# A change to a kernel

A Trainium2 kernel in Tile for eight cores. Each change is traced through the code before it is run; then its result is given, and at the end why.

## The inputs

From the reference program:

~~~python
kernel_name = 'mk_adaln_d1_jaxref_r8_900f2b'
~~~

The reference program's inputs, by name, type and shape, before any split over the cores:

~~~text
L0_attn_x: bfloat16 [8, 512, 128]
L0_attn_W_in: bfloat16 [384, 128]
L0_attn_W_zxbcdt: bfloat16 [772, 128]
L0_attn_conv_w: bfloat16 [512, 4]
L0_attn_conv_b: bfloat16 [512]
L0_attn_dt_bias: bfloat16 [4]
L0_attn_A_log: bfloat16 [4]
L0_attn_D_param: bfloat16 [4]
L0_attn_norm_pre_w: bfloat16 [128]
L0_attn_norm_gated_w: bfloat16 [256]
L0_attn_W_out: bfloat16 [128, 256]
L0_ffn_w_router: bfloat16 [128, 8]
L0_ffn_w1: bfloat16 [8, 128, 512]
L0_ffn_b1: bfloat16 [8, 512]
L0_ffn_w2: bfloat16 [8, 512, 128]
L0_ffn_b2: bfloat16 [8, 128]
L0_c: bfloat16 [8, 128]
L0_wmod: bfloat16 [128, 768]
~~~

## The kernel

This version passes the check below. Lines that stand in the diff are not repeated here, as marked.

~~~python
import numpy as np
import ml_dtypes
import concourse.bass as bass
from concourse import mybir
from concourse.replica_groups import get_cc_xor_peer_info
F32 = mybir.dt.float32
BF16 = mybir.dt.bfloat16
ACT = mybir.ActivationFunctionType
ALU = mybir.AluOpType
AX = mybir.AxisListType
ET = mybir.EngineType
P = 128
T = 512
NT = 4
H = 4
NE = 8
EPS = 1e-5
LN_EXP = "natural_log_exp_and_others"
def input_shard_spec():
    core = ("core_a", "core_b", "hbm")
    return {"L0_attn_x": (core, None, None), "L0_c": (core, None)}
def _constants():
    ident = np.eye(P, dtype=np.float32)
    rot = np.zeros((P, P), np.float32)
    for o in range(P):
        rot[o ^ 4, o] = 1.0
    upper = np.triu(np.ones((P, P), np.float32))
    lower = np.tril(np.ones((P, P), np.float32), -1)
    mask = -32768.0 * lower
    consts = np.concatenate([ident, rot, upper, -upper, lower, mask], axis=1)
    inv = 1.0 / 10000.0 ** (np.arange(0, 8, 2, dtype=np.float32) / 8)
    freqs = np.arange(T, dtype=np.float32)[None, :] * inv[:, None]
    d = np.arange(P)
    cos = np.cos(freqs)[d % 4]
    sin = np.sin(freqs)[d % 4] * np.where((d % 8) < 4, -1.0, 1.0)[:, None]
    rope = np.concatenate([cos, sin], axis=1)
    return consts.astype(ml_dtypes.bfloat16), rope.astype(ml_dtypes.bfloat16)
def bc(ap, shape):
    return ap.to_broadcast(shape)
def kernel(tc, ins, outs):
    nc = tc.nc
    out = outs[0]
    consts_np, rope_np = _constants()
    consts_d = nc.inline_tensor(consts_np)
    rope_d = nc.inline_tensor(rope_np)
    V, S, G, PE, SP = nc.vector, nc.scalar, nc.gpsimd, nc.tensor, nc.sync
    A = lambda name: ins[name][:]
# ... lines 48 to 55 stand in the diff
            return ps.tile([parts, width], dtype, tag="bank", name="bank")
        def obank(dtype=F32, width=512, parts=P):
            return pso.tile([parts, width], dtype, tag="obank", name="obank")
        def sbt(shape, dtype, name):
            return sb.tile(shape, dtype, name=name)
        x_sb = sbt([P, NT, P], BF16, "x_sb")
        cst = sbt([P, 6 * P], BF16, "cst")
        c_sb = sbt([P, 1], BF16, "c_sb")
        wmod = sbt([P, 6, P], BF16, "wmod")
        wq = sbt([P, P], BF16, "wq")
        rope = sbt([P, 2, T], BF16, "rope")
        wzx = sbt([P, 6, P], BF16, "wzx")
        wdt = sbt([H, P], BF16, "wdt")
        cw4 = sbt([4, T], BF16, "cw4")
        rows = sbt([6, P], BF16, "rows")
        npw = sbt([1, P], BF16, "npw")
        row1 = sbt([1, 12], BF16, "row1")
        wout = sbt([P, 2, P], BF16, "wout")
        w1 = sbt([P, NE, 512], BF16, "w1")
        w2 = sbt([P, NE, 4, P], BF16, "w2")
# ... lines 76 to 85 stand in the diff
        SP.dma_start(out=npw[:], in_=A("L0_attn_norm_pre_w").unsqueeze(0))
        SP.dma_start(out=wzx[:], in_=A("L0_attn_W_zxbcdt")[0:768, :].rearrange("(j p) d -> p j d", p=P))
        SP.dma_start(out=wdt[:], in_=A("L0_attn_W_zxbcdt")[768:772, :])
        SP.dma_start(out=rope[:], in_=rope_d[:].rearrange("p (a t) -> p a t", a=2))
        G.dma_start(out=row1[:, 0:4], in_=A("L0_attn_dt_bias").unsqueeze(0))
        G.dma_start(out=row1[:, 4:8], in_=A("L0_attn_A_log").unsqueeze(0))
        G.dma_start(out=row1[:, 8:12], in_=A("L0_attn_D_param").unsqueeze(0))
        SP.dma_start(out=rows[0:2, :], in_=A("L0_attn_norm_gated_w").rearrange("(j p) -> j p", p=P))
        SP.dma_start(out=rows[2:6, :], in_=A("L0_attn_conv_b").rearrange("(j p) -> j p", p=P))
        SP.dma_start(out=wout[:], in_=A("L0_attn_W_out").rearrange("o (j f) -> o j f", j=2))
        SP.dma_start(out=wr[:], in_=A("L0_ffn_w_router"))
        SP.dma_start(out=b1[:], in_=A("L0_ffn_b1"))
        SP.dma_start(out=b2[:], in_=A("L0_ffn_b2"))
        for g in range(2):
            sl = slice(4 * g, 4 * g + 4)
            SP.dma_start(out=w2[:, sl], in_=A("L0_ffn_w2")[sl].rearrange("e (p c) d -> p e c d", p=P))
            SP.dma_start(out=w1[:, sl], in_=A("L0_ffn_w1")[sl].rearrange("e d h -> d e h"))
        ident, rot = cst[:, 0:P], cst[:, P:2 * P]
        upper, nupper, lower = cst[:, 2 * P:3 * P], cst[:, 3 * P:4 * P], cst[:, 4 * P:5 * P]
        mask = cst[:, 5 * P:6 * P]
        S.preload_act_table_set(LN_EXP)
        ones = sbt([P, P], BF16, "ones")
        V.memset(ones[:], 1.0)
        eps_t = sbt([P, 1], F32, "eps_t")
        V.memset(eps_t[:], EPS)
        one_t = sbt([P, 1], F32, "one_t")
        V.memset(one_t[:], 1.0)
        hp = sbt([P, 4 + T], BF16, "hp")
        G.memset(hp[:, 0:4], 0.0)
        eio = sbt([P, NE], F32, "eio")
        G.iota(eio[:], [[1, NE]], base=0, channel_multiplier=0, allow_small_or_imprecise_dtypes=True)
        def warm(n):
# ... lines 118 to 124 stand in the diff
        sc = sbt([P, 1], BF16, "sc")
        S.activation(sg[:], c_sb[:], ACT.Exp, scale=-1.0)
        V.bn_stats(st1[:, 0, :], x_sb[:, 0, :])
        V.bn_stats(st1[:, 1, :], x_sb[:, 1, :])
        V.bn_stats(st1[:, 2, :], x_sb[:, 2, :])
        V.tensor_scalar_add(sg[:], sg[:], 1.0)
        V.bn_stats(st1[:, 3, :], x_sb[:, 3, :])
        V.reciprocal(sg[:], sg[:])
        for t in range(NT):
            V.bn_aggr(mv1[:, t, :], st1[:, t, :])
        V.tensor_mul(sc[:], sg[:], c_sb[:])
# ... lines 136 to 173 stand in the diff
        S.activation(npf[:], npw_ps[:, 0:1], ACT.Copy)
        wzT_ps = bank()
        for j in range(2):
            PE.matmul(wzT_ps[:, j * P:(j + 1) * P], wzx[:, j, :], ident, start=True, stop=True)
# ... lines 178 to 187 stand in the diff
            dst = wcT[:, j].rearrange("p k d -> p (k d)")
            if on_act:
                S.activation(dst, pst[:], ACT.Copy, scale=npf[:])
# ... lines 191 to 217 stand in the diff
        for q in range(2):
            PE.matmul(prm_ps[64 * q:64 * q + 64, 14:16], ones[0:1, 0:64], row1[:, 8 + q:12:2], start=True, stop=True)
        prf = sbt([P, 16], F32, "prf")
# ... lines 221 to 226 stand in the diff
        V.tensor_tensor(dtr[:], dtr[:], bc(prf[:, 6:10].unsqueeze(1), [P, NT, H]), op=ALU.add)
        nab = sbt([P, NT, H], F32, "nab")
        V.scalar_tensor_tensor(nab[:], dtr[:], -1.0, dtr[:], op0=ALU.mult, op1=ALU.min)
        u = sbt([P, NT, H], F32, "u")
        S.activation(u[:], nab[:], ACT.Exp)
        l1p = sbt([P, NT, H], F32, "l1p")
        S.activation(l1p[:], u[:], ACT.Ln, bias=one_t[:])
        S.preload_act_table_set("silu_and_others")
        V.tensor_mul(hp[:, 4:], qT[:], rq_ps[:])
        tap_weights(0, False)
        tap_weights(1, False)
        lo_b = sbt([P, NT, H], F32, "lo_b")
        V.scalar_tensor_tensor(lo_b[:], u[:], -0.5, u[:], op0=ALU.mult, op1=ALU.mult)
        V.tensor_add(lo_b[:], lo_b[:], u[:])
        V.tensor_tensor(l1p[:], l1p[:], lo_b[:], op=ALU.max)
        V.tensor_tensor(l1p[:], l1p[:], u[:], op=ALU.min)
        dt = sbt([P, NT, H], F32, "dt")
        V.scalar_tensor_tensor(dt[:], dtr[:], 0.0, l1p[:], op0=ALU.max, op1=ALU.add)
        adt = sbt([P, NT, H], F32, "adt")
# ... lines 246 to 271 stand in the diff
        go = sbt([P, 6, P], BF16, "go")
        BT, CT = xbc[:, 2, :], xbc[:, 3, :]
        off0 = (0, 3, 5)
        def conv(j):
            cps = bank()
            for k in range(4):
                PE.matmul(cps[:], wcT[:, j, k, :], hp[:, 1 + k:1 + k + T], start=(k == 0), stop=(k == 3))
            S.activation(xbc[:, j, :], cps[:], ACT.Silu, bias=prf[:, 2 + j:3 + j])
        def zproj(j):
            zps = bank()
            PE.matmul(zps[:], wzT[:, j * P:(j + 1) * P], hp[:, 4:], start=True, stop=True)
            S.activation(gz[:, j, :], zps[:], ACT.Silu)
        def cb(c):
            g_ps = bank()
            PE.matmul(g_ps[:, 0:T - c * P], BT[:, c * P:(c + 1) * P], CT[:, c * P:], start=True, stop=True)
            V.tensor_copy(gd[:, c, :], g_ps[:, 0:P])
            if c < 3:
# ... lines 289 to 294 stand in the diff
        zproj(1)
# ... lines 296 to 317 stand in the diff
            nonlocal first
            PE.matmul(pr_ps[:, dst * H:(dst + n) * H], w, ah[:, c0:c0 + n, :].rearrange("p c h -> p (c h)"), start=first, stop=False, skip_group_check=True)
            first = False
        pair(0, lower, 0, 3)
        pair(3, lower, 0, 2)
        pair(3, ones[:], 1, 2)
# ... lines 324 to 352 stand in the diff
            PE.matmul(d3, nupper, bc(ah[:, c, :].unsqueeze(2), [P, H, P]), start=False, stop=False, skip_group_check=True)
# ... lines 354 to 440 stand in the diff
        ex = sbt([P, NT, NE], F32, "ex")
        exd = sbt([P, NT, NE], F32, "exd")
        th = sbt([P, NT, NE], F32, "th")
        den = sbt([P, NT, 1], F32, "den")
        tif = sbt([P, NT, 2], F32, "tif")
        sel = sbt([P, NT, NE], F32, "sel")
# ... lines 447 to 541 stand in the diff
~~~

## The check

Each version is built for the chip and then run in the instruction-level simulator with its race detector on. The run must end, and the outputs must be finite and agree with the reference within bounds. A version can fail by a data race, a semaphore race, a deadlock, NaN or inf, wrong values, a read of memory that it has not written, or a refusal by the build. The simulator fills memory that was never written with NaN and refuses most reads of bytes that still belong to an earlier tile. Tile gives a tile its slot at its first write; tiles of one tag take their slots in the order in which the code first writes them, while other ready work may be reordered; a deadlock over slots is found when the kernel is built. The race detector takes semaphore waits and drains, with what follows from them, as order. Queue order serves between TensorE's matmuls and transposes, except in the row-tile case below; on another engine it does not order a compute instruction's write after an earlier compute instruction's read, whatever the distance. It also counts as data races, when nothing orders them, two engines on one PSUM bank and 32-partition quadrant, reads included; two matmuls from different row tiles of one tiling mode into one bank and quadrant; and two Pool instructions in which different Q7 cores both read or both write the same 16 partitions, the cores being counted from each operand's start partition. A wait on an engine's compute instruction covers its earlier compute instructions. Most reads of SBUF or PSUM bytes last written under another tensor's name are refused, padding included.

## Change 1, to the kernel above

~~~diff
--- before.py
+++ after.py
@@ -48,8 +48,8 @@
     with (
         tc.sbuf_pool(name="sb", bufs=1) as sb,
         tc.sbuf_pool(name="work", bufs=3) as wk,
-        tc.psum_pool(name="ps", bufs=6) as ps,
-        tc.psum_pool(name="pso", bufs=2) as pso,
+        tc.psum_pool(name="ps", bufs=5) as ps,
+        tc.psum_pool(name="pso", bufs=3) as pso,
         tc.manual_schedule(engines={ET.Activation, ET.DVE, ET.PE, ET.Pool, ET.SP}),
     ):
         def bank(dtype=F32, width=512, parts=P):
@@ -76,10 +76,10 @@
         b1 = sbt([NE, 512], BF16, "b1")
         b2 = sbt([NE, P], BF16, "b2")
         wr = sbt([P, NE], BF16, "wr")
+        S.dma_start(out=cst[:], in_=consts_d[:])
         with nc.allow_non_contiguous_dma(reason="one column"):
             S.dma_start(out=c_sb[:], in_=A("L0_c").rearrange("o d -> d o"))
-        S.dma_start(out=cst[:], in_=consts_d[:])
-        SP.dma_start(out=x_sb[:], in_=A("L0_attn_x")[0].rearrange("(p k) d -> p k d", k=NT))
+        SP.dma_start(out=x_sb[:].rearrange("p (a k) d -> p a k d", a=2), in_=A("L0_attn_x")[0].rearrange("(a p k) d -> p a k d", a=2, k=2))
         SP.dma_start(out=wmod[:], in_=A("L0_wmod").rearrange("k (m d) -> k m d", m=6))
         G.dma_start(out=wq[:], in_=A("L0_attn_W_in")[0:P, :])
         G.dma_start(out=cw4[:], in_=A("L0_attn_conv_w").rearrange("(j p) k -> j (p k)", j=4))
@@ -118,7 +118,7 @@
             w_ps = bank()
             for _ in range(n):
                 PE.matmul(w_ps[:], ones[:], bc(ones[:, 0:1], [P, T]), start=True, stop=True)
-        warm(9)
+        warm(6)
         st1 = sbt([P, NT, 6], F32, "st1")
         mv1 = sbt([P, NT, 2], F32, "mv1")
         sg = sbt([P, 1], F32, "sg")
@@ -136,38 +136,38 @@
         rs1 = sbt([P, NT, 1], F32, "rs1")
         S.activation(rs1[:], mv1[:, :, 1:2], ACT.Ln, bias=eps_t[:])
         S.activation(rs1[:], rs1[:], ACT.Exp, scale=-0.5)
+        mod_ps = obank()
+        for m in range(6):
+            PE.matmul(mod_ps[:, m:m + 1], wmod[:, m, :], sc[:], start=True, stop=True)
+        PE.matmul(mod_ps[:, P:2 * P], bc(sc[:], [P, P]), wmod[:, 5, :], start=True, stop=True)
         wqT_ps = bank()
         PE.matmul(wqT_ps[:, 0:2 * P], wq[:], cst[:, 0:2 * P], start=True, stop=True)
         cw_ps = obank()
         for k in range(4):
             PE.matmul(cw_ps[:, 4 * k:4 * k + 4], cw4[:, k::4], ident[0:4, 0:4], start=True, stop=True)
-        mod_ps = obank()
-        for m in range(6):
-            PE.matmul(mod_ps[:, m:m + 1], wmod[:, m, :], sc[:], start=True, stop=True)
-        PE.matmul(mod_ps[:, P:2 * P], bc(sc[:], [P, P]), wmod[:, 5, :], start=True, stop=True)
         wqT = sbt([P, 2, P], BF16, "wqT")
         S.activation(wqT[:].rearrange("p a d -> p (a d)"), wqT_ps[:, 0:2 * P], ACT.Copy)
         convf = sbt([P, 4, 4], F32, "convf")
-        V.tensor_copy(convf[:].rearrange("p k j -> p (k j)"), cw_ps[:, 0:16])
         dtap = sbt([P, 4, 4, P], BF16, "dtap")
         wcT = sbt([P, 4, 4, P], BF16, "wcT")
-        for j in (2, 3, 0, 1):
-            G.tensor_tensor(dtap[:, j], bc(ident.unsqueeze(1), [P, 4, P]), bc(convf[:, :, j].unsqueeze(2), [P, 4, P]), op=ALU.mult)
         xn = sbt([P, NT, P], BF16, "xn")
         mod = sbt([P, 6], F32, "mod")
         scale1 = sbt([P, 2], F32, "scale1")
         hT = sbt([P, T], BF16, "hT")
-        hT4 = hT[:].rearrange("d (p k) -> d k p", k=NT)
+        hT4 = hT[:].rearrange("d (a p k) -> d a k p", a=2, k=2)
         xnTs = [bank(BF16), bank(BF16)]
         for t in range(NT):
             V.tensor_scalar(xn[:, t, :], x_sb[:, t, :], mv1[:, t, 0:1], rs1[:, t, :], op0=ALU.subtract, op1=ALU.mult)
             PE.transpose(xnTs[t // 2][:, (t % 2) * P:(t % 2 + 1) * P], xn[:, t, :], ident)
             if t == 0:
                 V.tensor_copy(mod[:], mod_ps[:, 0:6])
+                V.tensor_copy(convf[:].rearrange("p k j -> p (k j)"), cw_ps[:, 0:16])
             if t == 1:
                 V.tensor_scalar_add(scale1[:], mod[:, 1:5:3], 1.0)
-        S.activation(hT4[:, 0:2], xnTs[0][:, 0:2 * P].rearrange("d (k p) -> d k p", k=2), ACT.Identity, scale=scale1[:, 0:1], bias=mod[:, 0:1])
-        V.tensor_scalar(hT4[:, 2:4], xnTs[1][:, 0:2 * P].rearrange("d (k p) -> d k p", k=2), scale1[:, 0:1], mod[:, 0:1], op0=ALU.mult, op1=ALU.add)
+        S.activation(hT4[:, 0], xnTs[0][:, 0:2 * P].rearrange("d (k p) -> d k p", k=2), ACT.Identity, scale=scale1[:, 0:1], bias=mod[:, 0:1])
+        V.tensor_scalar(hT4[:, 1], xnTs[1][:, 0:2 * P].rearrange("d (k p) -> d k p", k=2), scale1[:, 0:1], mod[:, 0:1], op0=ALU.mult, op1=ALU.add)
+        for j in (2, 3, 0, 1):
+            G.tensor_tensor(dtap[:, j], bc(ident.unsqueeze(1), [P, 4, P]), bc(convf[:, :, j].unsqueeze(2), [P, 4, P]), op=ALU.mult)
         npw_ps = bank()
         PE.matmul(npw_ps[:, 0:1], npw[:], ones[0:1, 0:1], start=True, stop=True)
         npf = sbt([P, 1], F32, "npf")
@@ -178,10 +178,10 @@
         PE.matmul(wzT_ps[:, 2 * P:2 * P + H], wdt[:], ident[0:H, 0:H], start=True, stop=True)
         wzT = sbt([P, 2 * P + H], BF16, "wzT")
         S.activation(wzT[:], wzT_ps[:, 0:2 * P + H], ACT.Copy, scale=npf[:])
+        q2_ps = bank()
+        PE.matmul(q2_ps[:], wqT[:, 1, :], hT[:], start=True, stop=True)
         q_ps = bank()
         PE.matmul(q_ps[:], wqT[:, 0, :], hT[:], start=True, stop=True)
-        q2_ps = bank()
-        PE.matmul(q2_ps[:], wqT[:, 1, :], hT[:], start=True, stop=True)
         def tap_weights(j, on_act):
             pst = bank()
             PE.matmul(pst[:], wzx[:, 2 + j, :], dtap[:, j].rearrange("p k d -> p (k d)"), start=True, stop=True)
@@ -191,27 +191,21 @@
             else:
                 V.tensor_scalar_mul(dst, pst[:], npf[:])
         qq = sbt([P, T], BF16, "qq")
-        S.activation(qq[:], q_ps[:], ACT.Square)
+        S.activation(qq[:], q2_ps[:], ACT.Square)
         ra = sbt([P, T], BF16, "ra")
         rb = sbt([P, T], BF16, "rb")
         qT = sbt([P, T], BF16, "qT")
         V.tensor_mul(ra[:], q_ps[:], rope[:, 0, :])
         V.tensor_mul(rb[:], q2_ps[:], rope[:, 1, :])
-        tap_weights(2, True)
         dt_ps = obank()
+        rt = sbt([P, NT], F32, "rt")
+        rtb = sbt([P, NT], BF16, "rtb")
+        warm(1)
         for t in range(NT):
             PE.matmul(dt_ps[:, 16 + t:17 + t], qq[:, t * P:(t + 1) * P], ones[:, 0:1], start=True, stop=True)
-        rt = sbt([P, NT], F32, "rt")
-        rtb = sbt([P, NT], BF16, "rtb")
         S.activation(rt[:], dt_ps[:, 16:20], ACT.Ln, bias=eps_t[:], scale=1.0 / P)
         S.activation(rtb[:], rt[:], ACT.Exp, scale=-0.5)
-        rq_ps = bank()
-        for t in range(NT):
-            PE.matmul(rq_ps[:, t * P:(t + 1) * P], bc(rtb[:, t:t + 1], [P, P]), ident, start=True, stop=True)
-        for t in range(NT):
-            for i, r in enumerate((ra, rb)):
-                PE.matmul(dt_ps[:, t * H:(t + 1) * H], r[:, t * P:(t + 1) * P], wzT[:, 2 * P:2 * P + H], start=(i == 0), stop=(i == 1))
-        tap_weights(3, True)
+        tap_weights(2, True)
         prm_ps = obank()
         PE.matmul(prm_ps[:, 0:6], rows[:], ident[0:6, 0:6], start=True, stop=True)
         PE.matmul(prm_ps[:, 6:14], ones[0:1, :], row1[:, 0:8], start=True, stop=True)
@@ -221,6 +215,14 @@
         S.activation(prf[:], prm_ps[:, 0:16], ACT.Copy)
         negA = sbt([P, H], F32, "negA")
         S.activation(negA[:], prf[:, 10:14], ACT.Exp)
+        rq_ps = bank()
+        for t in range(NT):
+            PE.matmul(rq_ps[:, t * P:(t + 1) * P], bc(rtb[:, t:t + 1], [P, P]), ident, start=True, stop=True)
+        for t in range(NT):
+            for i, r in enumerate((ra, rb)):
+                PE.matmul(dt_ps[:, t * H:(t + 1) * H], r[:, t * P:(t + 1) * P], wzT[:, 2 * P:2 * P + H], start=(i == 0), stop=(i == 1))
+        tap_weights(3, True)
+        warm(3)
         V.tensor_add(qT[:], ra[:], rb[:])
         dtr = sbt([P, NT, H], F32, "dtr")
         V.tensor_tensor(dtr[:], dt_ps[:, 0:16].rearrange("p (t h) -> p t h", h=H), bc(rtb[:].unsqueeze(2), [P, NT, H]), op=ALU.mult)
@@ -246,26 +248,25 @@
         V.scalar_tensor_tensor(adt[:], dt[:], -1.0, bc(negA[:].unsqueeze(1), [P, NT, H]), op0=ALU.mult, op1=ALU.mult)
         ah = sbt([P, NT, H], BF16, "ah")
         V.tensor_scalar_max(ah[:], adt[:], -120.0)
+        gbr = sbt([P, P], F32, "gbr")
+        S.activation(gbr[:], mod_ps[:, P:2 * P], ACT.Copy)
+        def floored(dst, src, shape, name):
+            sign = sbt(shape, F32, name + "_sign")
+            mag = sbt(shape, F32, name + "_mag")
+            G.tensor_scalar(sign[:], src, 0.0, 2.0, op0=ALU.is_ge, op1=ALU.mult)
+            G.tensor_scalar(mag[:], src, -1.0, 0.25, op0=ALU.mult, op1=ALU.max)
+            G.tensor_tensor(mag[:], mag[:], src, op=ALU.max)
+            G.tensor_scalar_add(sign[:], sign[:], -1.0)
+            G.tensor_tensor(dst, sign[:], mag[:], op=ALU.mult)
         gate = sbt([P, 1], F32, "gate")
-        gsign = sbt([P, 1], F32, "gsign")
-        V.tensor_scalar(gsign[:], mod[:, 2:3], 0.0, 2.0, op0=ALU.is_ge, op1=ALU.mult)
-        V.tensor_scalar(gate[:], mod[:, 2:3], -1.0, 0.25, op0=ALU.mult, op1=ALU.max)
-        V.tensor_tensor(gate[:], gate[:], mod[:, 2:3], op=ALU.max)
-        V.scalar_tensor_tensor(gate[:], gsign[:], -1.0, gate[:], op0=ALU.add, op1=ALU.mult)
-        gbr = sbt([P, P], F32, "gbr")
-        V.tensor_copy(gbr[:], mod_ps[:, P:2 * P])
-        gbs = sbt([P, P], F32, "gbs")
         gbb = sbt([P, P], BF16, "gbb")
-        V.tensor_scalar(gbs[:], gbr[:], 0.0, 2.0, op0=ALU.is_ge, op1=ALU.mult)
-        gbm = sbt([P, P], F32, "gbm")
-        V.tensor_scalar(gbm[:], gbr[:], -1.0, 0.25, op0=ALU.mult, op1=ALU.max)
-        V.tensor_tensor(gbm[:], gbm[:], gbr[:], op=ALU.max)
-        V.scalar_tensor_tensor(gbb[:], gbs[:], -1.0, gbm[:], op0=ALU.add, op1=ALU.mult)
         dga = sbt([P, P], BF16, "dga")
-        V.tensor_scalar_mul(dga[:], ident, gate[:])
         dD = sbt([P, 2, P], BF16, "dD")
+        floored(gate[:], mod[:, 2:3], [P, 1], "ga")
+        G.tensor_scalar_mul(dga[:], ident, gate[:])
         for j in range(2):
-            V.tensor_scalar_mul(dD[:, j, :], ident, prf[:, 14 + j:15 + j])
+            G.tensor_scalar_mul(dD[:, j, :], ident, prf[:, 14 + j:15 + j])
+        floored(gbb[:], gbr[:], [P, P], "gb")
         xbc = sbt([P, 4, T], BF16, "xbc")
         gz = sbt([P, 2, T], BF16, "gz")
         gd = sbt([P, NT, P], BF16, "gd")
@@ -289,6 +290,20 @@
                 V.tensor_copy(go[:, off0[c]:off0[c] + 3 - c, :], g_ps[:, P:T - c * P].rearrange("p (a l) -> p a l", l=P))
         for j in (2, 3, 0, 1):
             conv(j)
+        woT_ps = bank()
+        for j in range(2):
+            PE.matmul(woT_ps[:, j * P:(j + 1) * P], wout[:, j, :], dga[:], start=True, stop=True)
+        woT = sbt([P, 2, P], BF16, "woT")
+        for j in range(2):
+            V.tensor_scalar_mul(woT[:, j, :], woT_ps[:, j * P:(j + 1) * P], prf[:, j:j + 1])
+        def tile_cols(t):
+            a, k = divmod(t, 2)
+            return slice(256 * a + k, 256 * a + 256, 2)
+        xr_ps = bank()
+        for t in range(NT):
+            PE.matmul(xr_ps[:, t * P:(t + 1) * P], qT[:, tile_cols(t)], dga[:], start=True, stop=True)
+        xr = sbt([P, NT, P], F32, "xr")
+        V.tensor_add(xr[:].rearrange("p t d -> p (t d)"), xr_ps[:], x_sb[:].rearrange("p t d -> p (t d)"))
         zproj(0)
         cb(0)
         cb(1)
@@ -296,22 +311,6 @@
         cb(2)
         cb(3)
         S.preload_act_table_set(LN_EXP)
-        woT_ps = bank()
-        for j in range(2):
-            PE.matmul(woT_ps[:, j * P:(j + 1) * P], wout[:, j, :], dga[:], start=True, stop=True)
-        woT = sbt([P, 2, P], BF16, "woT")
-        for j in range(2):
-            V.tensor_scalar_mul(woT[:, j, :], woT_ps[:, j * P:(j + 1) * P], prf[:, j:j + 1])
-        xr_ps = bank()
-        for t in range(NT):
-            PE.matmul(xr_ps[:, t * P:(t + 1) * P], qT[:, t::4], dga[:], start=True, stop=True)
-        xr = sbt([P, NT, P], F32, "xr")
-        V.tensor_add(xr[:].rearrange("p t d -> p (t d)"), xr_ps[:], x_sb[:].rearrange("p t d -> p (t d)"))
-        b1_ps = pso.tile([P, 4, NE], F32, tag="obank", name="b1_ps")
-        for c in range(4):
-            PE.matmul(b1_ps[:, c, :], b1[:, c::4], ident[0:NE, 0:NE], start=True, stop=True)
-        b1f = sbt([P, 4, NE], F32, "b1f")
-        V.tensor_copy(b1f[:], b1_ps[:])
         pr_ps = obank()
         first = True
         def pair(dst, w, c0, n):
@@ -324,29 +323,12 @@
         pair(5, lower, 0, 1)
         pair(5, ones[:], 1, 1)
         pair(5, ones[:], 2, 1)
+        slot = {(0, 1): 0, (1, 2): 1, (2, 3): 2, (0, 2): 3, (1, 3): 4, (0, 3): 5}
         wp = sbt([P, 6, H], F32, "wp")
         S.activation(wp[:].rearrange("p a h -> p (a h)"), pr_ps[:, 0:24], ACT.Exp)
-        xt_ps = pso.tile([P, NT, 2, P], BF16, tag="obank", name="xt_ps")
-        for j in range(2):
-            for c in range(NT):
-                PE.transpose(xt_ps[:, c, j, :], xbc[:, j, c * P:(c + 1) * P], ident)
-        xt = sbt([P, NT, H, 64], BF16, "xt")
-        V.tensor_copy(xt[:].rearrange("p c h e -> p (c h e)"), xt_ps[:].rearrange("p c j e -> p (c j e)"))
-        xd = sbt([P, NT, H, 64], BF16, "xd")
-        for eng, c0 in ((G, 0), (V, 2)):
-            eng.tensor_tensor(xd[:, c0:c0 + 2].rearrange("p c h e -> p (c h) e"), xt[:, c0:c0 + 2].rearrange("p c h e -> p (c h) e"), bc(dt[:, c0:c0 + 2].rearrange("p c h -> p (c h)").unsqueeze(2), [P, 2 * H, 64]), op=ALU.mult)
         E = sbt([P, NT, H, P], BF16, "E")
         M = sbt([P, NT, H, P], BF16, "M")
-        V.tensor_mul(wp[:, 0:3], wp[:, 0:3], dt[:, 0:3])
-        V.tensor_mul(wp[:, 3:5], wp[:, 3:5], dt[:, 0:2])
-        V.tensor_mul(wp[:, 5:6], wp[:, 5:6], dt[:, 0:1])
-        xw = sbt([P, 6, H, 64], BF16, "xw")
-        def scaled(eng, a, n):
-            eng.tensor_tensor(xw[:, a:a + n].rearrange("p c h e -> p (c h) e"), xt[:, 0:n].rearrange("p c h e -> p (c h) e"), bc(wp[:, a:a + n].rearrange("p c h -> p (c h)").unsqueeze(2), [P, n * H, 64]), op=ALU.mult)
-        scaled(G, 3, 2)
-        scaled(G, 5, 1)
-        scaled(V, 0, 3)
-        for c in range(NT):
+        def decay(c):
             d_ps = bank()
             d3 = d_ps[:].rearrange("p (h l) -> p h l", h=H)
             PE.matmul(d3, ident, bc(mask.unsqueeze(1), [P, H, P]), start=True, stop=False, skip_group_check=True)
@@ -354,87 +336,153 @@
             for h in range(H):
                 PE.matmul(d3[:, h, :], bc(ah[:, c, h:h + 1], [P, P]), upper, start=False, stop=(h == H - 1), skip_group_check=True)
             S.activation(E[:, c].rearrange("p h l -> p (h l)"), d_ps[:], ACT.Exp)
+        def mask_cb(c):
             V.tensor_tensor(M[:, c], E[:, c], bc(gd[:, c, :].unsqueeze(1), [P, H, P]), op=ALU.mult)
-        dl = sbt([P, 2, 3 * P], BF16, "dl")
-        for j in range(2):
-            dl_ps = bank()
-            for z in range(1, NT):
-                for q in range(2):
-                    PE.matmul(dl_ps[64 * q:64 * q + 64, (z - 1) * P:z * P], bc(ah[:, z, 2 * j + q:2 * j + q + 1], [P, 64]), upper, start=True, stop=True)
-            S.activation(dl[:, j, :], dl_ps[:, 0:3 * P], ACT.Exp)
-        slot = {(0, 1): 0, (1, 2): 1, (2, 3): 2, (0, 2): 3, (1, 3): 4, (0, 3): 5}
-        yg = sbt([P, 2, T], BF16, "yg")
-        ysq = sbt([P, 2, T], BF16, "ysq")
-        yo = sbt([P, 2, 3 * P], BF16, "yo")
-        y_bank, o_bank = [], []
-        for j in range(2):
+        dl = [sbt([P, 2, P], BF16, "dl0"), sbt([P, 2, 2 * P], BF16, "dl1")]
+        zs = ((1,), (2, 3))
+        def decay_in(a):
+            dl_ps = obank()
+            n = len(zs[a])
+            for j in range(2):
+                for i, z in enumerate(zs[a]):
+                    for q in range(2):
+                        PE.matmul(dl_ps[64 * q:64 * q + 64, (j * n + i) * P:(j * n + i + 1) * P], bc(ah[:, z, 2 * j + q:2 * j + q + 1], [P, 64]), upper, start=True, stop=True)
+            S.activation(dl[a][:].rearrange("p j l -> p (j l)"), dl_ps[:, 0:2 * n * P], ACT.Exp)
+        xt = sbt([P, NT, H, 64], BF16, "xt")
+        xd = sbt([P, NT, H, 64], BF16, "xd")
+        xw = sbt([P, 6, H, 64], BF16, "xw")
+        def transposed(a):
+            xt_ps = pso.tile([P, 2, 2, P], BF16, tag="obank", name="xt_ps")
+            for j in range(2):
+                for k in range(2):
+                    PE.transpose(xt_ps[:, k, j, :], xbc[:, j, (2 * a + k) * P:(2 * a + k + 1) * P], ident)
+            V.tensor_copy(xt[:, 2 * a:2 * a + 2].rearrange("p c h e -> p (c h e)"), xt_ps[:].rearrange("p c j e -> p (c j e)"))
+            G.tensor_tensor(xd[:, 2 * a:2 * a + 2].rearrange("p c h e -> p (c h) e"), xt[:, 2 * a:2 * a + 2].rearrange("p c h e -> p (c h) e"), bc(dt[:, 2 * a:2 * a + 2].rearrange("p c h -> p (c h)").unsqueeze(2), [P, 2 * H, 64]), op=ALU.mult)
+        def scaled(eng, a, c, n):
+            eng.tensor_tensor(xw[:, a:a + n].rearrange("p c h e -> p (c h) e"), xt[:, c:c + n].rearrange("p c h e -> p (c h) e"), bc(wp[:, a:a + n].rearrange("p c h -> p (c h)").unsqueeze(2), [P, n * H, 64]), op=ALU.mult)
+        transposed(0)
+        transposed(1)
+        V.tensor_mul(wp[:, 0:3], wp[:, 0:3], dt[:, 0:3])
+        V.tensor_mul(wp[:, 3:5], wp[:, 3:5], dt[:, 0:2])
+        V.tensor_mul(wp[:, 5:6], wp[:, 5:6], dt[:, 0:1])
+        scaled(V, 0, 0, 1)
+        scaled(G, 3, 0, 2)
+        scaled(G, 5, 0, 1)
+        scaled(G, 1, 1, 2)
+        decay(0)
+        decay(1)
+        decay_in(0)
+        mask_cb(0)
+        mask_cb(1)
+        decay(2)
+        decay(3)
+        decay_in(1)
+        w2g = sbt([P, NE, 4, P], BF16, "w2g")
+        b2g = sbt([NE, P], BF16, "b2g")
+        for e in range(NE):
+            G.tensor_tensor(w2g[:, e], w2[:, e], bc(gbb[:].unsqueeze(1), [P, 4, P]), op=ALU.mult)
+            if e == 1:
+                G.tensor_mul(b2g[:], b2[:], gbb[0:NE, :])
+        yg = [sbt([P, 2, 256], BF16, "yg%d" % a) for a in range(2)]
+        ysq = [sbt([P, 2, 256], BF16, "ysq%d" % a) for a in range(2)]
+        yo = [sbt([P, 2, len(zs[a]) * P], BF16, "yo%d" % a) for a in range(2)]
+        y_bank = [None, None]
+        def y_skip(a):
             y_ps = bank()
-            PE.matmul(y_ps[:], dD[:, j, :], xbc[:, j, :], start=True, stop=False, skip_group_check=True)
-            y_bank.append(y_ps)
-        for j in range(2):
-            o_ps = bank()
-            for z in range(1, NT):
-                for c in range(z):
-                    PE.matmul(o_ps[:, (z - 1) * P:z * P], xw[:, slot[(c, z)], 2 * j:2 * j + 2, :].rearrange("p h e -> p (h e)"), go[:, off0[c] + z - c - 1, :], start=(c == 0), stop=(c == z - 1))
-            V.tensor_mul(yo[:, j, :], o_ps[:, 0:3 * P], dl[:, j, :])
-        for j in range(2):
-            y_ps = y_bank[j]
-            for c in range(NT):
-                for q in range(2):
-                    h = 2 * j + q
-                    PE.matmul(y_ps[64 * q:64 * q + 64, c * P:(c + 1) * P], xd[:, c, h, :], M[:, c, h, :], start=False, stop=False, skip_group_check=True)
-        for j in range(2):
-            y_ps = y_bank[j]
-            PE.matmul(y_ps[:, P:], ident, yo[:, j, :], start=False, stop=True, skip_group_check=True)
-            V.tensor_mul(yg[:, j, :], y_ps[:], gz[:, j, :])
-        S.activation(ysq[:, 0, :], yg[:, 0, :], ACT.Square)
-        V.tensor_mul(ysq[:, 1, :], yg[:, 1, :], yg[:, 1, :])
-        a_ps = bank()
-        s_ps = obank()
-        for t in range(NT):
+            y_bank[a] = y_ps[:].rearrange("p (j l) -> p j l", j=2)
             for j in range(2):
-                PE.matmul(a_ps[:, t * P:(t + 1) * P], yg[:, j, t::4], woT[:, j, :], start=(j == 0), stop=(j == 1))
-        for t in range(NT):
+                PE.matmul(y_bank[a][:, j, :], dD[:, j, :], xbc[:, j, 256 * a:256 * a + 256], start=(j == 0), stop=False, skip_group_check=True)
+        def y_off(a):
+            o_ps = obank()
+            n = len(zs[a])
             for j in range(2):
-                PE.matmul(s_ps[:, t:t + 1], ysq[:, j, t::4], ones[:, 0:1], start=(j == 0), stop=(j == 1))
+                for i, z in enumerate(zs[a]):
+                    for c in range(z):
+                        PE.matmul(o_ps[:, (j * n + i) * P:(j * n + i + 1) * P], xw[:, slot[(c, z)], 2 * j:2 * j + 2, :].rearrange("p h e -> p (h e)"), go[:, off0[c] + z - c - 1, :], start=(c == 0), stop=(c == z - 1))
+            V.tensor_mul(yo[a][:].rearrange("p j l -> p (j l)"), o_ps[:, 0:2 * n * P], dl[a][:].rearrange("p j l -> p (j l)"))
+        def y_diag(a):
+            for j in range(2):
+                for c in (2 * a, 2 * a + 1):
+                    for q in range(2):
+                        h = 2 * j + q
+                        PE.matmul(y_bank[a][64 * q:64 * q + 64, j, (c - 2 * a) * P:(c - 2 * a + 1) * P], xd[:, c, h, :], M[:, c, h, :], start=False, stop=False, skip_group_check=True)
+        def y_sum(a):
+            PE.matmul(y_bank[a][:, :, 256 - len(zs[a]) * P:], ident, yo[a][:], start=False, stop=True, skip_group_check=True)
+        def y_gate(a):
+            V.tensor_mul(yg[a][:], y_bank[a], gz[:, :, 256 * a:256 * a + 256])
+        a_bank, s_bank = [None, None], [None, None]
+        def out_proj(a):
+            a_bank[a] = bank()
+            for k in range(2):
+                for j in range(2):
+                    PE.matmul(a_bank[a][:, k * P:(k + 1) * P], yg[a][:, j, k::2], woT[:, j, :], start=(j == 0), stop=(j == 1))
+        def y_norm(a):
+            s_bank[a] = obank()
+            for k in range(2):
+                for j in range(2):
+                    PE.matmul(s_bank[a][:, k:k + 1], ysq[a][:, j, k::2], ones[:, 0:1], start=(j == 0), stop=(j == 1))
         rg = sbt([P, NT], F32, "rg")
-        S.activation(rg[:], s_ps[:, 0:NT], ACT.Ln, bias=eps_t[:], scale=1.0 / 256)
-        S.activation(rg[:], rg[:], ACT.Exp, scale=-0.5)
         x1 = sbt([P, NT, P], F32, "x1")
         st2 = sbt([P, NT, 6], F32, "st2")
         mv2 = sbt([P, NT, 2], F32, "mv2")
-        def x1_of(t):
-            V.scalar_tensor_tensor(x1[:, t, :], a_ps[:, t * P:(t + 1) * P], rg[:, t:t + 1], xr[:, t, :], op0=ALU.mult, op1=ALU.add)
-        x1_of(0)
-        x1_of(1)
-        for t in range(NT):
-            V.bn_stats(st2[:, t, :], x1[:, t, :])
-            if t < 2:
-                x1_of(t + 2)
-        for t in range(NT):
-            V.bn_aggr(mv2[:, t, :], st2[:, t, :])
-        warm(10)
-        rs2 = sbt([P, NT, 1], F32, "rs2")
-        S.activation(rs2[:], mv2[:, :, 1:2], ACT.Ln, bias=eps_t[:])
-        S.activation(rs2[:], rs2[:], ACT.Exp, scale=-0.5)
+        rs2 = sbt([P, NT], F32, "rs2")
+        xn2 = sbt([P, NT, P], BF16, "xn2")
+        h2T = [sbt([P, 256], BF16, "h2T%d" % a) for a in range(2)]
+        mhalf = sbt([P, 2], F32, "mhalf")
+        G.memset(mhalf[:], -0.5)
+        def x1_half(a):
+            for k in range(2):
+                t = 2 * a + k
+                V.scalar_tensor_tensor(x1[:, t, :], a_bank[a][:, k * P:(k + 1) * P], rg[:, t:t + 1], xr[:, t, :], op0=ALU.mult, op1=ALU.add)
+        def stats(a):
+            for t in (2 * a, 2 * a + 1):
+                V.bn_stats(st2[:, t, :], x1[:, t, :])
+            for t in (2 * a, 2 * a + 1):
+                V.bn_aggr(mv2[:, t, :], st2[:, t, :])
+        def normed(a):
+            xnT2 = bank(BF16)
+            for k in range(2):
+                t = 2 * a + k
+                V.tensor_scalar(xn2[:, t, :], x1[:, t, :], mv2[:, t, 0:1], rs2[:, t:t + 1], op0=ALU.subtract, op1=ALU.mult)
+                PE.transpose(xnT2[:, k * P:(k + 1) * P], xn2[:, t, :], ident)
+            return xnT2
+        def h2_half(a, xnT2):
+            V.tensor_scalar(h2T[a][:], xnT2[:, 0:256], scale1[:, 1:2], mod[:, 3:4], op0=ALU.mult, op1=ALU.add)
+        y_skip(0)
+        y_off(0)
+        y_diag(0)
+        y_sum(0)
+        y_gate(0)
+        S.activation(ysq[0][:], yg[0][:], ACT.Square)
+        y_skip(1)
+        y_off(1)
+        mask_cb(2)
+        mask_cb(3)
+        out_proj(0)
+        y_diag(1)
+        y_norm(0)
+        S.activation(rg[:, 0:2], s_bank[0][:, 0:2], ACT.Ln, bias=eps_t[:], scale=1.0 / 256)
+        S.activation(rg[:, 0:2], rg[:, 0:2], ACT.Exp, scale=-0.5)
+        y_sum(1)
+        x1_half(0)
+        stats(0)
+        S.activation(rs2[:, 0:2], mv2[:, 0:2, 1], ACT.Ln, bias=eps_t[:])
+        S.activation(rs2[:, 0:2], rs2[:, 0:2], ACT.Exp, scale=-0.5)
         S.preload_act_table(ACT.Gelu_apprx_tanh)
-        xn2 = sbt([P, NT, P], BF16, "xn2")
-        xnT2 = bank(BF16)
-        for t in range(NT):
-            V.tensor_scalar(xn2[:, t, :], x1[:, t, :], mv2[:, t, 0:1], rs2[:, t, :], op0=ALU.subtract, op1=ALU.mult)
-            PE.transpose(xnT2[:, t * P:(t + 1) * P], xn2[:, t, :], ident)
-        h2T = sbt([P, T], BF16, "h2T")
-        V.tensor_scalar(h2T[:], xnT2[:], scale1[:, 1:2], mod[:, 3:4], op0=ALU.mult, op1=ALU.add)
-        w2g = sbt([P, NE, 4, P], BF16, "w2g")
-        for e in range(NE):
-            G.tensor_tensor(w2g[:, e], w2[:, e], bc(gbb[:].unsqueeze(1), [P, 4, P]), op=ALU.mult)
-        b2g = sbt([NE, P], BF16, "b2g")
-        G.tensor_mul(b2g[:], b2[:], gbb[0:NE, :])
-        def router_logits():
-            lg_ps = obank()
-            for t in range(NT):
-                PE.matmul(lg_ps[:, t * NE:(t + 1) * NE], h2T[:, t * P:(t + 1) * P], wr[:], start=True, stop=True)
-            return lg_ps
+        y_gate(1)
+        out_proj(1)
+        warm(4)
+        xnT2 = normed(0)
+        V.tensor_mul(ysq[1][:], yg[1][:], yg[1][:])
+        h2_half(0, xnT2)
+        y_norm(1)
+        b1_ps = pso.tile([P, 4, NE], F32, tag="obank", name="b1_ps")
+        for c in range(4):
+            PE.matmul(b1_ps[:, c, :], b1[:, c::4], ident[0:NE, 0:NE], start=True, stop=True)
+        b1f = sbt([P, 4, NE], F32, "b1f")
+        V.tensor_copy(b1f[:], b1_ps[:])
+        V.tensor_scalar(rg[:, 2:4], s_bank[1][:, 0:2], 1.0 / 256, EPS, op0=ALU.mult, op1=ALU.add)
+        G.tensor_tensor(rg[:, 2:4], rg[:, 2:4], mhalf[:], op=ALU.pow)
         lg = sbt([P, NT, NE], F32, "lg")
         top = sbt([P, NT, 8], F32, "top")
         tix = sbt([P, NT, 8], mybir.dt.uint32, "tix")
@@ -447,95 +495,125 @@
         sel2 = sbt([P, NT, NE], F32, "sel2")
         wgt = sbt([P, NT, NE], F32, "wgt")
         wgb = sbt([P, NT, NE], BF16, "wgb")
-        wT = sbt([NE, T], BF16, "wT")
+        wT = [sbt([NE, 256], BF16, "wT%d" % a) for a in range(2)]
         acc = sbt([P, NT, P], F32, "acc")
-        def router_a(lg_ps):
-            V.tensor_copy(lg[:].rearrange("p t e -> p (t e)"), lg_ps[:, 0:NT * NE])
-            for t in range(NT):
+        def router_a(a):
+            s2 = slice(2 * a, 2 * a + 2)
+            lg_ps = obank()
+            for k in range(2):
+                PE.matmul(lg_ps[:, k * NE:(k + 1) * NE], h2T[a][:, k * P:(k + 1) * P], wr[:], start=True, stop=True)
+            V.tensor_copy(lg[:, s2].rearrange("p t e -> p (t e)"), lg_ps[:, 0:2 * NE])
+            for t in (2 * a, 2 * a + 1):
                 V.max(top[:, t, :], lg[:, t, :])
-            V.tensor_tensor(ex[:], lg[:], bc(top[:, :, 0:1], [P, NT, NE]), op=ALU.subtract)
-            for t in range(NT):
+            for t in (2 * a, 2 * a + 1):
                 V.max_index(tix[:, t, :], top[:, t, :], lg[:, t, :])
-            V.tensor_copy(tif[:], tix[:, :, 0:2])
-            eio3 = bc(eio[:].unsqueeze(1), [P, NT, NE])
-            V.tensor_tensor(sel[:], eio3, bc(tif[:, :, 0:1], [P, NT, NE]), op=ALU.is_equal)
-            V.tensor_tensor(sel2[:], eio3, bc(tif[:, :, 1:2], [P, NT, NE]), op=ALU.is_equal)
-            V.tensor_add(sel[:], sel[:], sel2[:])
-        def router_b():
-            S.activation(th[:].rearrange("p t e -> p (t e)"), ex[:].rearrange("p t e -> p (t e)"), ACT.Tanh, scale=0.5)
-            V.tensor_scalar(exd[:], th[:], -1.0, 1.0, op0=ALU.mult, op1=ALU.add)
-            V.reciprocal(exd[:], exd[:])
-            V.scalar_tensor_tensor(ex[:], th[:], 1.0, exd[:], op0=ALU.add, op1=ALU.mult)
-            V.reduce_sum(den[:], ex[:], axis=AX.X)
-            V.reciprocal(den[:], den[:])
-            V.tensor_mul(sel[:], sel[:], ex[:])
-            V.tensor_tensor(wgt[:], sel[:], bc(den[:], [P, NT, NE]), op=ALU.mult)
-            V.tensor_copy(wgb[:], wgt[:])
-        def router_c1():
-            wT_ps = pso.tile([NE, T], BF16, tag="obank", name="wT_ps")
-            for t in range(NT):
-                PE.transpose(wT_ps[:, t * P:(t + 1) * P], wgb[:, t, :], ident)
-            V.tensor_copy(wT[:], wT_ps[:])
-        def router_c2():
+            V.tensor_tensor(ex[:, s2], lg[:, s2], bc(top[:, s2, 0:1], [P, 2, NE]), op=ALU.subtract)
+            V.tensor_copy(tif[:, s2], tix[:, s2, 0:2])
+            S.activation(th[:, s2].rearrange("p t e -> p (t e)"), ex[:, s2].rearrange("p t e -> p (t e)"), ACT.Tanh, scale=0.5)
+        def router_b(a):
+            s2 = slice(2 * a, 2 * a + 2)
+            eio3 = bc(eio[:].unsqueeze(1), [P, 2, NE])
+            V.tensor_scalar(exd[:, s2], th[:, s2], -1.0, 1.0, op0=ALU.mult, op1=ALU.add)
+            V.tensor_tensor(sel[:, s2], eio3, bc(tif[:, s2, 0:1], [P, 2, NE]), op=ALU.is_equal)
+            V.reciprocal(exd[:, s2], exd[:, s2])
+            V.tensor_tensor(sel2[:, s2], eio3, bc(tif[:, s2, 1:2], [P, 2, NE]), op=ALU.is_equal)
+            V.scalar_tensor_tensor(ex[:, s2], th[:, s2], 1.0, exd[:, s2], op0=ALU.add, op1=ALU.mult)
+            V.tensor_add(sel[:, s2], sel[:, s2], sel2[:, s2])
+            V.reduce_sum(den[:, s2], ex[:, s2], axis=AX.X)
+            V.tensor_mul(sel[:, s2], sel[:, s2], ex[:, s2])
+            V.reciprocal(den[:, s2], den[:, s2])
+            V.tensor_tensor(wgt[:, s2], sel[:, s2], bc(den[:, s2], [P, 2, NE]), op=ALU.mult)
+            V.tensor_copy(wgb[:, s2], wgt[:, s2])
+        def router_c1(a):
+            wT_ps = pso.tile([NE, 256], BF16, tag="obank", name="wT_ps")
+            for k in range(2):
+                PE.transpose(wT_ps[:, k * P:(k + 1) * P], wgb[:, 2 * a + k, :], ident)
+            V.tensor_copy(wT[a][:], wT_ps[:])
+        def router_c2(a):
             bb_ps = obank()
-            for t in range(NT):
-                PE.matmul(bb_ps[:, t * P:(t + 1) * P], wT[:, t * P:(t + 1) * P], b2g[:], start=True, stop=True)
-            V.tensor_add(acc[:].rearrange("p t d -> p (t d)"), bb_ps[:], x1[:].rearrange("p t d -> p (t d)"))
-        mine = sbt([P, NT, P], BF16, "mine")
+            for k in range(2):
+                PE.matmul(bb_ps[:, k * P:(k + 1) * P], wT[a][:, k * P:(k + 1) * P], b2g[:], start=True, stop=True)
+            V.tensor_add(acc[:, 2 * a:2 * a + 2].rearrange("p t d -> p (t d)"), bb_ps[:, 0:256], x1[:, 2 * a:2 * a + 2].rearrange("p t d -> p (t d)"))
+        mine = [sbt([P, 2, P], BF16, "mine%d" % a) for a in range(2)]
+        EARLY = 2
+        steps = [(0, e, c) for e in range(EARLY) for c in range(4)]
+        steps += [(2, e, c) for e in range(EARLY, NE) for c in range(4)]
+        steps += [(1, e, c) for e in range(EARLY) for c in range(4)]
         hts = {}
-        steps = [(e, c) for e in range(NE) for c in range(4)]
         o_cur = None
-        def up(e, c):
+        def up(part, e, c):
             h_ps = bank()
-            PE.matmul(h_ps[:], w1[:, e, c::4], h2T[:], start=True, stop=True)
             ht = wk.tile([P, T], BF16, tag="ht%d" % c, name="ht")
-            S.activation(ht[:], h_ps[:], ACT.Gelu_apprx_tanh, bias=b1f[:, c, e:e + 1])
-            hts[(e, c)] = ht
-        def down(e, c):
+            n = 512 if part == 2 else 256
+            for a in ((0, 1) if part == 2 else (part,)):
+                o = 256 * a if part == 2 else 0
+                PE.matmul(h_ps[:, o:o + 256], w1[:, e, c::4], h2T[a][:], start=True, stop=True)
+            S.activation(ht[:, 0:n], h_ps[:, 0:n], ACT.Gelu_apprx_tanh, bias=b1f[:, c, e:e + 1])
+            hts[(part, e, c)] = ht
+        def down(part, e, c):
             nonlocal o_cur
             if c == 0:
                 o_cur = obank()
-            ht = hts.pop((e, c))
-            for t in range(NT):
+            ht = hts.pop((part, e, c))
+            tiles = range(4) if part == 2 else range(2)
+            for t in tiles:
                 PE.matmul(o_cur[:, t * P:(t + 1) * P], ht[:, t * P:(t + 1) * P], w2g[:, e, c, :], start=(c == 0 and t == 0), stop=(c == 3), skip_group_check=True)
             if c == 3:
-                dst = mine if e == NE - 1 else acc
-                for t in range(NT):
-                    V.scalar_tensor_tensor(dst[:, t, :], o_cur[:, t * P:(t + 1) * P], wgt[:, t, e:e + 1], acc[:, t, :], op0=ALU.mult, op1=ALU.add)
+                for i in tiles:
+                    t = i + 2 * (part == 1)
+                    last = (e == NE - 1 and t < 2) or (part == 1 and e == EARLY - 1)
+                    dst = mine[t // 2][:, t % 2, :] if last else acc[:, t, :]
+                    V.scalar_tensor_tensor(dst, o_cur[:, i * P:(i + 1) * P], wgt[:, t, e:e + 1], acc[:, t, :], op0=ALU.mult, op1=ALU.add)
         pend = 0
-        for i, (e, c) in enumerate(steps):
-            up(e, c)
-            if i == 1:
-                lg_ps = router_logits()
-                router_a(lg_ps)
-            if i == 2:
-                router_b()
-            if i == 8:
-                router_c1()
-            if i == 9:
-                router_c2()
-            n = 0 if i < 10 else (2 if i % 3 == 0 and i - pend > 3 else 1)
+        def downs(n):
+            nonlocal pend
             for _ in range(n):
                 down(*steps[pend])
                 pend += 1
-        while pend < len(steps):
-            down(*steps[pend])
-            pend += 1
-        every = sbt([P, 8, NT * P], BF16, "every")
-        flat = mine[:].rearrange("p t d -> p (t d)")
-        with tc.collective(replica_groups=[list(range(8))], shared_outs=[every[:]], sems=1) as cc:
-            (recv,) = cc.sems
+        for i, step in enumerate(steps):
+            if i == 8:
+                h2_half(1, xnT2)
+            up(*step)
+            if i == 1:
+                router_a(0)
+                x1_half(1)
+                stats(1)
+                V.tensor_scalar_add(rs2[:, 2:4], mv2[:, 2:4, 1], EPS)
+                G.tensor_tensor(rs2[:, 2:4], rs2[:, 2:4], mhalf[:], op=ALU.pow)
+                router_b(0)
+            if i == 6:
+                router_c1(0)
+                xnT2 = normed(1)
+                router_c2(0)
+            if i == 9:
+                router_a(1)
+                router_b(1)
+            if i == 12:
+                router_c1(1)
+            if i == 13:
+                router_c2(1)
+            if i >= 7:
+                downs(1)
+                if i % 4 == 0 and i - pend > 3:
+                    downs(1)
+        downs(len(steps) - pend)
+        every = [sbt([P, 8, 256], BF16, "every%d" % a) for a in range(2)]
+        flat = [m[:].rearrange("p k d -> p (k d)") for m in mine]
+        out4 = out.rearrange("b (a p k) d -> a p b (k d)", a=2, k=2)
+        with tc.collective(replica_groups=[list(range(8))], shared_outs=[ev[:] for ev in every], sems=2) as cc:
             for arm in tc.SwitchCoreId([ET.Pool, ET.SP], n=128):
                 r = arm.logical % 8
                 base = arm.logical - r
                 if r:
                     peer = get_cc_xor_peer_info(arm.logical, r)
-                    cc.remote_dma(every[:, r, :], flat, remote_sem=recv, pid=peer.peer_pid, routing_id=peer.peer_routing_id, dma_engine_mask=peer.peer_dma_mask)
+                    for a in range(2):
+                        cc.remote_dma(every[a][:, r, :], flat[a], remote_sem=cc.sems[a], pid=peer.peer_pid, routing_id=peer.peer_routing_id, dma_engine_mask=peer.peer_dma_mask)
                 else:
-                    cc.wait_entry_barrier(synchronizes=[every[:]])
+                    cc.wait_entry_barrier(synchronizes=[ev[:] for ev in every])
                     n = 0
                     for q in range(1, 8):
                         n += bin(get_cc_xor_peer_info(base + q, q).peer_dma_mask).count("1")
-                    cc.wait_inc(recv, n, acquire=[every[:]])
-                    SP.dma_start(out=out[0].rearrange("(p k) d -> p (k d)", p=P), in_=flat)
-                    SP.dma_start(out=out[1:8].rearrange("b (p k) d -> p b k d", p=P), in_=every[:, 1:8].rearrange("p b (k d) -> p b k d", d=P))
+                    for a in range(2):
+                        SP.dma_start(out=out4[a, :, 0, :], in_=flat[a])
+                        cc.wait_inc(cc.sems[a], n, acquire=[every[a][:]])
+                        SP.dma_start(out=out4[a, :, 1:8, :], in_=every[a][:, 1:8, :])
~~~

### Trace

1. Hunks in order.
- `ps` 6→5 and `pso` 2→3, so PSUM stays at 8 banks.
- The `cst` load moves ahead of `c_sb`. `x_sb` gets row map 256a+2p+k.
- `warm(9)` becomes `warm(6)`.
- `mod_ps` is first written before `cw_ps`. The `convf` copy moves into the loop, and `dtap` on Pool moves after `hT`.
- q2 goes before q, `qq` squares q2, and prm goes ahead of rq.
- `gbr` moves to ScalarE, and the gates move to Pool through `floored`.
- `woT`/`xr` move ahead of `zproj`.
- Decay, y, norm, router and FFN are split into halves a=0,1 with new tiles.
- The collective has two semaphores, two `every` tiles and output map `out4`.

2. Row map. `x_sb` tile t=2a+k, partition p holds row 256a+2p+k. `hT4` `"d (a p k) -> d a k p"` puts xnTs[a], column block k, at column 256a+2p+k. `tile_cols(t)`: t=0 is 0:256:2, t=1 is 1:256:2, t=3 is 257:512:2, 128 columns each. `yg[a][:, j, k::2]` and `out4` `"b (a p k) d -> a p b (k d)"` agree. The map is consistent.

3. Does squaring q2 alter the norm? `rot[o ^ 4, o] = 1.0` is a permutation of d, and the `ones` matmul sums over all d. The sum is the same.

4. The obank tag with three slots: mod, cw, dt, then prm. Does prm wait for mod, whose last reader `gbr` sits on ScalarE behind `prf`, which reads prm? In strict rotation that would be a cycle. The old code with two slots had cw, mod, dt, prm and read mod_ps for `gbr` on VectorE after the `prf` add, so rotation would have been a cycle there too, yet it passed. Slots come from a free pool. Here cw is freed by the `convf` copy at t==0, before anything prm needs, so prm takes that slot. pr_ps comes after `prf`, `dtr` and `gbr` have run. No cycle.

5. Later obanks: xt(0), xt(1), dl0, dl1, o0, o1, s0, s1, b1, lg(0), wT(0), bb(0), then o_cur. Each is read by VectorE or ScalarE before a third successor needs it. In VectorE order `b1f` precedes the `rg[:, 2:4]` read of s1, and both banks are written earlier on PE. While o_cur is open, lg(1), wT(1) and bb(1) cycle through the other two slots. This closes.

6. The bank tag with five slots. Early: warm, wqT, xnT0, xnT1, npw; wzT takes the unread warm slot or wqT's. q2, q, warm, pst and rq follow, with q and q2 freed by `ra`, `rb` and `qq`. In the tail y0, y1 and a0 are live together. a1 follows `y_gate(1)`, and y0 went at `y_gate(0)`. a1 then lives until `x1_half(1)` at i==1, beside xnT2 and two h_ps freed by Gelu. At most four or five are held, and no release sits behind its own waiter.

7. Engine cycles around the halves. VectorE: `x1_half(0)` waits for `rg[:, 0:2]`, which ScalarE makes from s0; PE issues `y_norm(0)` after `y_diag(1)`, which needs M[2], M[3], issued earlier on VectorE. `y_gate(1)` then needs `y_sum(1)`, which is before it on PE. `out_proj(1)` follows. `normed(0)` needs `rs2[:, 0:2]`, already on ScalarE. No loop.

8. y accumulation. `start=(j == 0)` clears the bank's bits for all four quadrants; j=1 finds clear bits and overwrites, as the Trainium skill's PSUM page describes for a matmul without the first flag. `y_diag` adds into 64-partition halves, whose columns were set by skip. `y_sum(0)` writes `[:, :, 128:]` from yo[0] [P,2,128], which is chunk 1; `y_sum(1)` writes `[:, :, 0:]` from [P,2,256], chunks 2 and 3. Offsets (j·n+i)·P match the `p j l` flattening of `yo` and `dl`. The o_ps groups finish one after another. Correct.

9. `xw` slots: scaled(0,0,1), (3,0,2), (5,0,1), (1,1,2) give slots 0:c0, 3:c0, 4:c1, 5:c0, 1:c1, 2:c2, matching `slot`. All six are written before `y_off`.

10. Pool legality. `floored` reads `mod` and `gbr`, both SBUF. `rg[:, 2:4]` is first produced by VectorE from PSUM, then raised on Pool; `mhalf` is written by `G.memset`. All Pool operands start at partition 0, so each core keeps its own 16 partitions. Is `ALU.pow` in a Pool tensor_tensor accepted? The Trainium skill does not say; the shapes match ([P,2] each), and the bases are a mean square or variance plus EPS, so positive and finite. Left as residual risk.

11. `floored` arithmetic: 2·(src≥0)−1 times max(−src, 0.25, src), the old formula. `sign` and `mag` have names per call, so no tile is shared.

12. FFN schedule, 40 steps: 8 part 0, 24 part 2, 8 part 1. i=7: pend 1. i=8: `h2_half(1)` before `up(8)`, which is the first to read h2T[1]; pend 3. i=9: pend 4, so step 3 reads `acc[:, 0:2]`, written by `router_c2(0)` at i=6. i=12: 8; i=13: `router_c2(1)`, pend 9; i=16: 13, covering step 11, the first to need acc[:, 2:4]. Each read follows its write.

13. `ht` slots: three per c allow a lag of 12. The largest lag is 8, after `up(7)`. Part 0 and part 1 write and read only 256 columns, so no unwritten half is read.

14. Last writes: part 2, e=7, t<2 goes to mine[0]; part 1, e=1 goes to mine[1] for t=2,3. Part 1 reads acc[:, 2:4] after part 2's e=7 wrote it. Both `mine` tiles are whole.

15. PSUM sharing: `gbr` on ScalarE reads the bank that VectorE's `mod` copy read long before; q2 is read by ScalarE and VectorE. Tile serialises two engines on one bank. b1's K=8 and other small matmuls start at partition 0, so row tiles do not differ.

16. Collective. Each peer sends one DMA per half, half a incrementing `cc.sems[a]`, so the count n per semaphore is unchanged. `wait_entry_barrier` names both `every` tiles. Each wait acquires `every[a]` before the store reads `every[a][:, 1:8, :]`; slot 0 is never read. The `flat[a]` store before the wait reads only local `mine`. The stores cover disjoint rows of `out`. `cc`'s internals are not shown, but semaphores are not shared between halves.

17. Space: halves replace whole tiles of equal size, and `gbs`, `gbm` make way for `sign`, `mag`. Growth is small.

18. Weighing: no fault followed to an end. The riskiest new access is the one-bank-fewer tag with a1 held into the FFN loop, closed by `x1_half(1)` at i==1; the unproved item is Pool `pow`. The forecast is a pass.

Verdict before the run: it passes the check (chance of passing: 77 in 100).

### Result

The version was refused by the build.

~~~text
AssertionError: tensor_tensor on nc.gpsimd: max with in0 dt.float32, in1 dt.float32 and out dt.float32 has no Pool-engine datapath: with a floating-point out the Pool engine runs only pow, or add, subtract and mult on floating-point inputs (neuron-cc: NCC_IBIR766 "the Pool engine only supports pow/add/subtract/mult for float TensorTensor", or NCC_IXCG966 / NCC_IXCG083 when in0 is a 32- or 64-bit integer); use nc.vector.tensor_tensor
~~~

## Trying a fix

The message refuses a `tensor_tensor` on `nc.gpsimd` whose op is max, with float32 `in0`, `in1` and `out`: a floating-point output leaves the Pool engine only pow, add, subtract and mult. The line is `G.tensor_tensor(mag[:], mag[:], src, op=ALU.max)` in `floored`, which the change introduced; the old code took this maximum on VectorE. The first call, for `gate`, already reaches it, and the call for `gbb` would repeat it. The other printed Pool `tensor_tensor` calls use mult or pow. A repair that stays on Pool must do without a two-tensor max. Moving that one op to VectorE would also do, but sign times src gives |src| exactly with mult, so `floored` can stay wholly on Pool, as the change intended.

~~~diff
--- before.py
+++ after.py
@@ -255,7 +255,7 @@
             mag = sbt(shape, F32, name + "_mag")
             G.tensor_scalar(sign[:], src, 0.0, 2.0, op0=ALU.is_ge, op1=ALU.mult)
-            G.tensor_scalar(mag[:], src, -1.0, 0.25, op0=ALU.mult, op1=ALU.max)
-            G.tensor_tensor(mag[:], mag[:], src, op=ALU.max)
             G.tensor_scalar_add(sign[:], sign[:], -1.0)
+            G.tensor_tensor(mag[:], sign[:], src, op=ALU.mult)
+            G.tensor_scalar(mag[:], mag[:], 1.0, 0.25, op0=ALU.mult, op1=ALU.max)
             G.tensor_tensor(dst, sign[:], mag[:], op=ALU.mult)
         gate = sbt([P, 1], F32, "gate")
~~~

The sign is exactly 1 or -1, so its product with src is |src|, and the scalar form with mult and max, accepted before the refused line, floors it at 0.25. The values equal the old ones, and neither the op count nor any tile changes. What remains is what the refusal hid: the PSUM slots under the 5 and 3 split, the Pool pow, which the message allows, and the two-semaphore collective. None shows a fault, so a pass is likelier. Chance of passing: 72 in 100.

The patched version passed the check.

The run confirms that the build accepts the reordered `floored` and that the rest of the change passes the check with it; the patched version was not run on a chip. The patch cures the fault. Both calls are mended by the one edit, every operation of `floored` stays on Pool, and no part of the change is given up. The run does not test the PSUM split or the collective alone.

## Why change 1 failed

The rule comes from the message: with a floating-point output, a Pool `tensor_tensor` runs pow, or add, subtract and mult on floating-point inputs, whatever the memory or partitions. Before the change the two-tensor maxima for `gate` and `gbm` ran on VectorE, so no Pool instruction had to take one.

On a chip. The build refuses this version, so no program exists and nothing reaches a chip.

The trace in hindsight. Step 10 went wrong. It is headed "Pool legality", yet it tested memory space and start partitions and asked about an operation only for `ALU.pow`, which the message names as allowed. Step 11 went over the `floored` arithmetic, max included, without asking whether Pool runs `max` on two tensors. Step 18 then carried pow forward as "the unproved item"; the patched version keeps both Pool pow calls and passes.

The printed diff marked the place. One removed line was `V.tensor_tensor(gate[:], gate[:], mod[:, 2:3], op=ALU.max)` on VectorE, with a like line for `gbm`, and the new line in `floored` puts the same operation on `G`. In the printed lines of the kernel before the change, the Pool `tensor_tensor` and `tensor_mul` calls are all multiplications, so nothing there showed max to be legal on Pool. Listing each moved operation with its engine would have isolated it; the exact refusal rests on the rule in the message.

Step 6 also errs in saying that y0, y1 and a0 are live together: `out_proj(0)` reads `yg[0]`, which `y_gate(0)`, the last reader of y0, writes, so y0 is done before a0 is first written. At most two of those three are held at once, and its conclusion stands.

To carry over. When elementwise work moves from VectorE to Pool, check the operation of each moved `tensor_tensor` against what Pool runs with a floating-point output (pow, or add, subtract and mult on floating-point inputs), apart from memory and partition checks.
